# A change to a kernel

A Trainium2 kernel in raw Bass. Each change is traced through the code before it is run; then its result is given, and at the end why.

## The inputs

From the reference program:

~~~python
kernel_name = 'mk_xattn_ffn_d1_seqx_r2_94b504'
~~~

The reference program's inputs, by name, type and shape:

~~~text
x: float32 [32, 256, 512]
ctx_1024: float32 [32, 256, 512]
mask_BxS2_bf1: bool [32, 256]
mask_BxSxS2_bk0: bool [32, 256, 256]
L0_xattn_Wq: float32 [512, 512]
L0_xattn_Wk: float32 [512, 512]
L0_xattn_Wv: float32 [512, 512]
L0_xattn_Wo: float32 [512, 512]
L0_ffn_tile_sigs: float32 [8, 32]
L0_ffn_W: float32 [8, 512, 512]
L0_ffn_b: float32 [8, 512]
~~~

## The kernel

This version passes the check below. Parts that the changes do not touch are left out, as marked.

~~~python
from contextlib import ExitStack
import numpy as np
import concourse.bass as bass
from concourse import mybir
F32 = mybir.dt.float32
F32R = mybir.dt.float32r
I32 = mybir.dt.int32
U32 = mybir.dt.uint32
U8 = mybir.dt.uint8
U16 = mybir.dt.uint16
BF16 = mybir.dt.bfloat16
ALU = mybir.AluOpType
ACT = mybir.ActivationFunctionType
AX = mybir.AxisListType
P = 128
B, S, DM = 32, 256, 512
H, DH = 16, 32
KC = DM // P
# ... lines 19 to 26 left out
NE, DP = 8, 32
PB = P // B
NR = (S + NE * (PB - 1)) // PB
# ... lines 30 to 35 left out
def wait_alone(eng, sem, value, passed):
    wait(eng, sem, value)
    if not isinstance(value, int):
        eng.sem_inc(passed, 1)
def wait(eng, sem, value):
    if isinstance(value, int) and value <= 0:
        return
    eng.wait_ge(sem, value)
# ... lines 44 to 66 left out
        self.groups = B // nb
# ... lines 68 to 82 left out
class Short:
    def __init__(self):
        self.nb, self.c = 2, 4
# ... lines 86 to 92 stand in the diff
            return stack.enter_context(nc.sbuf_tensor(name, shape, dt))
        def sem(name):
            return top.enter_context(nc.semaphore(name))
        pS = top.enter_context(nc.psum_tensor("pS", [P, 2, 2 * 512], F32))
        pT = top.enter_context(nc.psum_tensor("pT", [P, 2, 512], F32))
        pA = top.enter_context(nc.psum_tensor("pA", [P, 2, 512], F32))
        ident = sb("ident", [P, P])
        neg_half = sb("neg_half", [P, 1])
        gather_rows = sb("gather_rows", [P, NR], I32)
        scatter_rows = sb("scatter_rows", [P, NR], I32)
# ... lines 103 to 113 stand in the diff
        w_hi["o"] = sb("wo_hi", [P, KC, DM], F32R, attn_stack)
        w_lo["o"] = sb("wo_lo", [P, KC, DM], F32R, attn_stack)
        FULL = f = Form(1, NBLKS)
        st = ExitStack()
# ... lines 118 to 124 left out
        f.x_sb = sb("x_f", [P, f.c, DM], F32, st)
# ... lines 126 to 129 left out
        f.bias = sb("bias_f", [P, f.c, f.nbk, BK], F32, st)
# ... lines 131 to 134 left out
        f.vd = sb("vd_f", [P, f.slots, H // 2, 2 * DH], F32, st)
        f.s_sb = sb("s_f", [P, f.nbk, H * BK], F32, st)
        f.row = sb("row_f", [P, 2, 4, H], F32, st)
        f.pt = sb("pt_f", [P, f.nbk, H // 2, P], F32, st)
# ... lines 139 to 145 stand in the diff
        SHORT = h = Short()
        st = ExitStack()
# ... lines 148 to 156 left out
        h.bias = sb("bias", [P, 2 * h.c, BK], F32, st)
# ... lines 158 to 165 left out
        h.x_sb = sb("x", [P, 2 * h.c, DM], F32, st)
# ... lines 167 to 170 left out
        h.row = sb("row", [P, h.c, 4, H], F32, st)
# ... lines 172 to 181 left out
        r1 = sb("r1", [P, 3, 2], F32, prep)
# ... lines 183 to 192 left out
        h.s_sb = sb("s", [P, h.c, H * BK], F32, st)
# ... lines 194 to 200 stand in the diff
        c_before, c_expert, c_first, c_upto, c_batch, c_pos = columns(choose, CHOOSE)
        c_slot, c_block = columns(slots, SLOTS)
        attn_stack.close()
        wf_hl = sb("wf_hl", [P, NE, 2 * KC * DM], F32R)
        FIRST_FREE, LATER_FREE, LAST_FREE = (0, 1, 2, 4, 5), (6, 7), (3,)
        wf_loaded = [sem(f"wf_loaded_{t}") for t in range(NE)]
        wf_hi_ready = [sem(f"wf_hi_ready_{t}") for t in range(NE)]
        wf_lo_pool = sem("wf_lo_pool")
        wf_lo_dve = sem("wf_lo_dve")
        wf_lo_ready = sem("wf_lo_ready")
        def part_of(t, n):
            return wf_hl[:, t, n * KC * DM:(n + 1) * KC * DM]
        def load_expert(sp, t):
            sp.dma_start(part_of(t, 1).bitcast(F32).rearrange("p (c n) -> p c n", c=KC),
                         wf[t].rearrange("(c p) n -> p c n", p=P)).then_inc(wf_loaded[t], 16)
        def expert_high(act, t):
            act.wait_ge(wf_loaded[t], 16)
            act.copy(part_of(t, 0), part_of(t, 1).bitcast(F32)).then_inc(wf_hi_ready[t], 1)
        def expert_low(eng, t, first=0, last=KC - 1):
            eng.wait_ge(wf_hi_ready[t], 1)
            part = slice(first * DM, (last + 1) * DM)
            return eng.tensor_tensor(part_of(t, 1)[:, part], part_of(t, 1)[:, part].bitcast(F32),
                                     part_of(t, 0)[:, part].bitcast(F32), ALU.subtract)
        mask_loaded = sem("mask_loaded")
# ... lines 225 to 232 left out
        wo_loaded = sem("wo_loaded")
# ... lines 234 to 236 left out
        w_lo_ready = {n: sem(f"w{n}_lo_ready") for n in "qkvo"}
        bias_loaded = sem("bias_loaded")
        pool_passed, dve_passed, sync_passed = sem("pool_passed"), sem("dve_passed"), sem("sync_passed")
# ... lines 240 to 242 left out
        rv = sem("route_vector")
        rp = sem("route_product")
        FOUND = 3 + 5
        MATCHED = FOUND + 10
# ... lines 247 to 274 left out
        y_stat_ready = sem("y_stat_ready")
# ... lines 276 to 281 stand in the diff
        xt_lo_ready = sem("xt_lo_ready")
# ... lines 283 to 318 left out
        all_a_drained = [sem(f"all_a_drained_{b}") for b in range(2)]
# ... lines 320 to 328 stand in the diff
                row = sp.snap(g * (c * P) + q * P) if not isinstance(g, int) else g * c * P + q * P
                if not (isinstance(g, int) and g == 0):
                    b, count = f.output_read(g - 1, q)
                    wait(sp, all_a_drained[b], count)
                sp.dma_start(f.x_sb[:, q, :], x[bass.ds(row, P), :]).then_inc(all_x_loaded[q], 16)
# ... lines 334 to 343 left out
            def load_mask(g):
                b0 = first_batch(g)
                wait_alone(sp, all_bias_ready, g * c, sync_passed)
                for n in range(f.nbk):
                    sp.dma_start(f.mask_u8[:, :, n, :],
                                 mask[f.first_block + n, :, bass.ds(b0, f.nb)].rearrange("p b q k -> p (b q) k"))\
                        .then_inc(all_mask_in, 16)
# ... lines 351 to 358 stand in the diff
                for q in range(c):
                    load_x(i, q)
# ... lines 361 to 367 stand in the diff
            sp.wait_ge(all_q_done, f.groups * KC)
            sp.wait_ge(all_v_done, f.groups * f.nt)
# ... lines 370 to 376 stand in the diff
                wait(pool, all_ctx_hi_ready, g + 1)
                pool.tensor_tensor(f.ctx_lo[:].rearrange("p c s k -> p s c k"), f.ctx_raw[:],
                                   f.ctx_hi[:].bitcast(F32).rearrange("p c s k -> p s c k"), ALU.subtract)\
                    .then_inc(all_ctx_lo_ready, 1)
            def rstd(g, q):
                n = g * c + q
                wait_alone(pool, all_mom_ready, n + 1, pool_passed)
                pool.tensor_scalar(f.rstd[:, q, 0:1], f.mom[:, q, 1:2], EPS, None, ALU.add).then_inc(all_var_ready, 1)
                pool.wait_ge(all_var_ready, n + 1)
                pool.tensor_tensor(f.rstd[:, q, 1:2], f.rstd[:, q, 0:1], neg_half[:], ALU.pow).then_inc(all_rstd_ready, 1)
                wait_alone(pool, all_rstd_ready, n + 1, pool_passed)
                pool.tensor_scalar(f.rstd[:, q, 2:3], f.mom[:, q, 0:1], f.rstd[:, q, 1:2], -1.0,
# ... lines 389 to 400 stand in the diff
                wait(pool, all_s_drained, g * (c * f.nbk))
                wait_alone(pool, all_pad_ready, g + 1, pool_passed)
                for q in range(c):
                    pool.tensor_scalar(f.bias[:, q].rearrange("p n k -> p (n k)"),
                                       f.mask_u8[:, q].rearrange("p n k -> p (n k)"),
                                       f.pad_big[:, q:q + 1], -BIG, ALU.mult, ALU.add).then_inc(all_bias_ready, 1)
# ... lines 407 to 418 left out
        def full_scalar(act, f):
# ... lines 420 to 465 left out
            def normalise(g, q):
                n = g * c + q
                wait(act, all_shift_ready, n + 1)
                wait(act, all_xt_done, n + 1 - c)
                act.activation(f.xn[:, q, :], f.x_sb[:, q, :], ACT.Identity, bias=f.rstd[:, q, 2:3],
                               scale=f.rstd[:, q, 1:2]).then_inc(all_xn_ready, 1)
# ... lines 472 to 490 left out
                    ot_high(i, q)
            group(0)
            with act.Fori(1, f.groups) as i:
                group(i)
            for t in FIRST_FREE + LATER_FREE + LAST_FREE:
                expert_high(act, t)
        def full_vector(dve, f):
            c = f.c
            dve.memset(f.kd[:], 0.0).then_inc(all_zeroed, 1)
            dve.memset(f.vd[:], 0.0).then_inc(all_zeroed, 1)
            def moments(g, q):
                n = g * c + q
                dve.wait_ge(all_x_loaded[q], 16 * g + 16)
                dve.bn_stats(f.stat[:, q, :], f.x_sb[:, q, :]).then_inc(all_stat_ready, 1)
# ... lines 505 to 507 left out
            def xt_low(g, q):
                dve.wait_ge(all_xt_hi_ready, g * c + q + 1)
                t = slice(q * P, (q + 1) * P)
                dve.tensor_tensor(f.xt_lo[:, :, t], pT[:, q % 2, :].rearrange("p (c n) -> p c n", c=KC),
                                  f.xt_hi[:, :, t].bitcast(F32), ALU.subtract).then_inc(all_t_drained[q % 2], 2)
            def mask_scores(i, q):
# ... lines 514 to 516 left out
                for k in range(f.nbk):
                    u = n * f.nbk + k
                    dve.wait_ge(all_s_done, u + 1)
                    ring = (q * f.nbk + k) % 2
# ... lines 521 to 532 left out
            def row_sums(i, q):
# ... lines 534 to 540 left out
                dve.reciprocal(f.row[:, q % 2, 3, :], f.row[:, q % 2, 2, :]).then_inc(all_inv_ready, 1)
            def o_scale(i, q):
# ... lines 543 to 547 left out
                dve.tensor_tensor(f.o_sb[:].rearrange("p (h e) -> p h e", h=H),
                                  pA[:, b, :].rearrange("p (h e) -> p h e", h=H),
                                  f.row[:, q % 2, 3, :].unsqueeze(2).broadcast_to([P, H, DH]), ALU.mult)\
                    .then_inc(all_a_drained[b], 1)
            def ot_low(i, q):
                dve.wait_ge(ot_hi_ready, i * c + q + 1)
                dve.tensor_tensor(f.ot_lo[:].rearrange("p c n -> p (c n)"), pT[:, q % 2, :],
                                  f.ot_hi[:].rearrange("p c n -> p (c n)").bitcast(F32), ALU.subtract)\
                    .then_inc(all_t_drained[q % 2], 2)
# ... lines 557 to 569 stand in the diff
            def group(i):
# ... lines 571 to 587 left out
        def full_tensor(pe, f):
# ... lines 589 to 643 left out
            def scores(i, q):
                for n in range(f.nbk):
                    u = (i * c + q) * f.nbk + n
                    ring = (q * f.nbk + n) % 2
                    wait(pe, all_s_drained, u - 1)
                    for m in range(KC):
# ... lines 650 to 653 left out
                        for g2 in range(2):
                            half = slice(g2 * 64, (g2 + 1) * 64)
# ... lines 656 to 712 left out
        def short_sync(sp, h):
# ... lines 714 to 720 left out
            def load_x(t):
                r = t % (2 * h.c)
                wait(sp, added, t + 1 - 2 * h.c)
                sp.dma_start(h.x_sb[:, r, :], x[t * P:(t + 1) * P, :]).then_inc(x_loaded[r], 16)
            def load_mask(g):
                b0 = h.nb * g
                wait(sp, bias_ready, h.c * g)
                sp.dma_start(h.mask_u8[:], mask[NBLKS - 1, :, b0:b0 + h.nb].rearrange("p b q k -> p (b q) k"))\
# ... lines 729 to 736 stand in the diff
            for c in range(KC):
# ... lines 738 to 752 left out
            load_x(2)
# ... lines 754 to 762 stand in the diff
                    g, q = divmod(t, h.c)
                    if q == 0 and g + 2 < h.groups:
# ... lines 765 to 772 left out
                    if t == h.tiles - 5:
                        sp.wait_ge(kt_done, h.groups)
                        sp.wait_ge(q_done, KC * h.groups)
                        sp.wait_ge(v_done, h.groups)
                        load_expert_set(sp, FIRST_FREE)
                    if t == h.tiles - 2:
                        sp.wait_ge(s_done, h.tiles)
                        sp.wait_ge(s_drained, h.tiles)
                        load_expert_set(sp, LATER_FREE)
                store_y(h.tiles - 2)
                sp.wait_ge(op_done, h.tiles)
# ... lines 784 to 790 stand in the diff
                pool.wait_ge(ctx_hi_ready, g + 1)
                pool.tensor_tensor(h.ctx_lo[:, g % 2].rearrange("p c s k -> p s c k"), h.ctx_raw[:],
                                   h.ctx_hi[:, g % 2].bitcast(F32).rearrange("p c s k -> p s c k"), ALU.subtract)\
# ... lines 794 to 799 left out
            def rstd(t):
# ... lines 801 to 803 left out
                pool.tensor_scalar(r[:, 0:1], h.mom[:, t % h.c, 1:2], EPS, None, ALU.add).then_inc(var_ready, 1)
                pool.wait_ge(var_ready, t + 1)
                pool.tensor_tensor(r[:, 1:2], r[:, 0:1], neg_half[:], ALU.pow).then_inc(rstd_ready, 1)
# ... lines 807 to 818 stand in the diff
                wait(pool, s_drained, h.c * (g - 1))
                pool.wait_ge(pad_ready, g + 1)
                for q in range(h.c):
                    pool.tensor_scalar(h.bias[:, (h.c * g + q) % (2 * h.c), :], h.mask_u8[:, q, :],
                                       h.pad_big[:, q:q + 1], -BIG, ALU.mult, ALU.add).then_inc(bias_ready, 1)
# ... lines 824 to 829 left out
            pool.memset(neg_half[:], -0.5).then_inc(half_set, 1)
# ... lines 831 to 835 left out
            mask_bias(0)
# ... lines 837 to 842 stand in the diff
                .then_inc(w_lo_ready["o"], 1)
            xt_low(1)
            normalise_p(0)
            def tiles():
                for t in range(h.tiles):
# ... lines 848 to 856 left out
                    if q == 1 and g + 2 < h.groups:
# ... lines 858 to 863 stand in the diff
                        ins.then_inc(wf_lo_pool, 1)
# ... lines 865 to 871 stand in the diff
                return pS[:, 1, b * 512:(b + 1) * 512]
            def ctx_high(g):
                act.wait_ge(ctx_loaded, 16 * h.nb * (g + 1))
                wait(act, v_done, g - 1)
                act.copy(h.ctx_hi[:, g % 2].rearrange("p c s k -> p s c k"), h.ctx_raw[:]).then_inc(ctx_hi_ready, 1)
            def xt_high(g):
                act.wait_ge(xt_loaded, 16 * (g + 1))
                wait(act, q_done, KC * g)
                for k in range(KC):
                    act.copy(h.xt_hi[:, k, :], h.xt_raw[:, k, :]).then_inc(xt_hi_ready, 1)
            def k_copy(g):
                act.wait_ge(k_done, g + 1)
                act.copy(h.k_sb[:], bank(0)).then_inc(q_drained[0], 1)
# ... lines 885 to 902 left out
            def q_copy(g, m):
                act.wait_ge(q_done, KC * g + m + 1)
                act.copy(h.qt[:, g % 2, m, :], bank(m % 2)).then_inc(q_drained[m % 2], 1)
            def exps(t):
# ... lines 907 to 909 left out
                act.activation(p, p, ACT.Exp, scale=h.rstd[:, t % h.c, 2:3]).then_inc(exp_ready, 1)
            def pt_copy(t):
                for b in range(2):
                    act.wait_ge(pt_done, 2 * t + b + 1)
                    act.copy(h.pt[:, 4 * b:4 * b + 4, :].rearrange("p r n -> p (r n)"), pT[:, b, :]).then_inc(p_copied, 1)
            def ot_high(t):
# ... lines 916 to 921 stand in the diff
            act.dma_start(sig[:], sigs_t).then_inc(chosen_loaded, 16)
            act.dma_start(pe_sb[:], pe_t).then_inc(chosen_loaded, 16)
            act.dma_start(choose[:], choose_d).then_inc(chosen_loaded, 16)
            act.dma_start(ident[:], ident_d).then_inc(ident_loaded, 16)
# ... lines 926 to 936 left out
            act.copy(w_hi["v"][:].rearrange("p c n -> p (c n)"), wv_raw[:]).then_inc(w_hi_ready["v"], 1)
# ... lines 938 to 949 left out
            def tiles():
                for t in range(h.tiles):
# ... lines 952 to 973 left out
                    if q == 2 and g + 2 < h.groups:
                        k_copy(g + 2)
# ... lines 976 to 984 stand in the diff
            def moments(t):
                r = t % (2 * h.c)
                dve.wait_ge(x_loaded[r], 16 * (t // (2 * h.c) + 1))
                dve.bn_stats(h.stat[:, t % 2, :], h.x_sb[:, r, :]).then_inc(stat_ready, 1)
# ... lines 989 to 991 left out
            def mask_scores(t):
# ... lines 993 to 1004 left out
                dve.scalar_tensor_tensor(p, h.row[:, t % h.c, 0, :].unsqueeze(2).broadcast_to([P, H, BK]), FLOOR, p,
                                         ALU.max, ALU.subtract).then_inc(shifted, 1)
            def row_sums(t):
                row = h.row[:, t % h.c]
                dve.wait_ge(exp_ready, t + 1)
                dve.tensor_reduce(row[:, 1, :], h.s_sb[:, t % h.c, :].rearrange("p (h k) -> p h k", h=H),
                                  AX.X, ALU.add).then_inc(sum_ready, 1)
                dve.wait_ge(sum_ready, t + 1)
                dve.tensor_scalar(row[:, 2, :], row[:, 1, :], TINY, None, ALU.max).then_inc(floored, 1)
                dve.wait_ge(floored, t + 1)
                dve.reciprocal(row[:, 3, :], row[:, 2, :]).then_inc(inv_ready, 1)
            def ot_low(t):
                dve.wait_ge(ot_hi_ready, t + 1)
                dve.tensor_tensor(h.ot_lo[:].rearrange("p c n -> p (c n)"), pA[:, 0, :],
                                  h.ot_hi[:].rearrange("p c n -> p (c n)").bitcast(F32), ALU.subtract)\
# ... lines 1020 to 1031 stand in the diff
            step = [0]
            def done(ins):
                step[0] += 1
                ins.then_inc(rv, 1)
                dve.wait_ge(rv, step[0])
            def low(n, raw):
                dve.wait_ge(w_hi_ready[n], 1)
                dve.tensor_tensor(w_lo[n][:].rearrange("p c n -> p (c n)"), raw[:],
                                  w_hi[n][:].rearrange("p c n -> p (c n)").bitcast(F32), ALU.subtract)\
                    .then_inc(w_lo_ready[n], 1)
            def low_part(n, raw, c):
                dve.wait_ge(w_hi_ready[n], c + 1)
                dve.tensor_tensor(w_lo[n][:, c, :], raw[:, c * DM:(c + 1) * DM], w_hi[n][:, c, :].bitcast(F32), ALU.subtract)\
                    .then_inc(w_lo_ready[n], 1)
# ... lines 1046 to 1086 left out
            done(dve.tensor_tensor(match[:, :, 1, :], match[:, :, 0, :], halves_wide(c_pos, PB * NR), ALU.mult))
            dve.wait_ge(mask_loaded, 16)
            dve.tensor_reduce(early[:], mask_early[:].rearrange("p k n -> p (k n)").bitcast(U32), AX.X, ALU.max)\
# ... lines 1090 to 1095 stand in the diff
            done(dve.tensor_copy(expert_of[:], started[:]))
            low("v", wv_raw)
            dve.wait_ge(early_sum, 1)
            dve.tensor_scalar(short_flag[:], pA[0:1, 1, 300:301], 0.0, None, ALU.is_equal).then_inc(flag_ready, 1)
# ... lines 1100 to 1127 left out
        def short_tensor(pe, h):
# ... lines 1129 to 1137 left out
            def project_k(g):
                pe.wait_ge(ctx_lo_ready, g + 1)
                dst = free_bank(0, 3 * g)
# ... lines 1141 to 1145 left out
            def transpose_k(g):
                dst = free_bank(1, 4 * g)
# ... lines 1148 to 1153 left out
            def project_q(g, m):
                if g > 0:
                    pe.wait_ge(xt_lo_ready, KC * (g + 1))
                dst = free_bank(m % 2, (3 * g + 1, 4 * g + 1, 3 * g + 2, 4 * g + 2)[m])
# ... lines 1158 to 1164 left out
            def project_v(g):
                dst = free_bank(1, 4 * g + 3)
# ... lines 1167 to 1171 left out
            def scores(t):
# ... lines 1173 to 1177 left out
                for m in range(KC):
                    for g2 in range(2):
                        half = slice(g2 * 64, (g2 + 1) * 64)
# ... lines 1181 to 1246 left out
            def tiles():
                for t in range(h.tiles):
# ... lines 1249 to 1264 left out
                    if q == 3 and g + 2 < h.groups:
                        transpose_k(g + 2)
                        project_q(g + 2, 0)
# ... lines 1268 to 1294 stand in the diff
                pool.wait_ge(y2_ready, j + 1)
                pool.indirect_dma_start(out, bass.IndirectOffsetOnAxis(ap=scatter_rows[:, j:j + 1], axis=0),
# ... lines 1297 to 1303 stand in the diff
                if j + R - 1 < NR:
                    gather(j + R - 1)
                scatter(j)
            for r in range(R):
# ... lines 1308 to 1381 stand in the diff
                for c in range(KC):
                    for m, (a, part) in enumerate(((hi, 0), (hi, 1), (lo, 0))):
                        o = (part * KC + c) * DM
                        w = wf_hl[:, bass.ds(e, 1), o:o + DM].rearrange("p a n -> p (a n)")
                        mm = pe.matmul(pA[:, r % 2, :], a[:, c * P:(c + 1) * P], w,
# ... lines 1387 to 1408 stand in the diff
                for r in range(3):
                    eng.wait_ge(x_loaded[r], 16)
                eng.wait_ge(ident_loaded, 16)
                eng.wait_ge(zeroed, 4)
                eng.wait_ge(bias_ready, SHORT.c)
                eng.wait_ge(mom_ready, 3)
                eng.wait_ge(scale_ready, 2)
                eng.wait_ge(ctx_lo_ready, 2)
                eng.wait_ge(xt_lo_ready, 2 * KC)
                eng.wait_ge(w_lo_ready["k"], KC)
                eng.wait_ge(w_lo_ready["q"], KC)
                eng.wait_ge(w_lo_ready["v"], 1)
                eng.wait_ge(w_lo_ready["o"], 1)
                eng.wait_ge(q_drained[0], 5)
                eng.wait_ge(q_drained[1], 5)
                eng.wait_ge(s_done, 2)
# ... lines 1425 to 1431 stand in the diff
                with eng.If(short == 1):
                    short_part()
                with eng.Else():
                    prologue_over(eng)
                    full_part(eng, FULL)
# ... lines 1437 to 1442 stand in the diff
                experts_gpsimd(pool)
# ... lines 1444 to 1455 left out
def position_table():
    pos = np.arange(S, dtype=np.float32)[:, None]
    div = np.exp(np.arange(0, DP, 2, dtype=np.float32) * np.float32(-np.log(10000.0) / DP))
    ang = (pos * div).astype(np.float32)
    pe = np.zeros((S, DP), np.float32)
# ... lines 1461 to 1466 stand in the diff
    slot = np.concatenate([PB * np.arange(NR) + i for i in range(PB)])
    place = np.stack([(p // B == i) for i in range(PB)]).astype(np.float32)
    upto = (np.arange(NE)[None, :] < np.arange(NE)[:, None]).astype(np.float32)
    rows = lambda v: np.broadcast_to(np.asarray(v, np.float32)[None, :], (P, len(v)))
# ... lines 1471 to 1475 left out
def kernel(**inputs):
# ... lines 1477 to 1484 left out
    rows = np.concatenate([np.arange(h * DH, (h + 1) * DH) for h in head_order])
    choose, slots, place = route_tables()
    arrays = {
        "x": a["x"].reshape(B * S, DM),
        "x_t": a["x"].reshape(B // 2, 2 * S, KC, P).transpose(0, 3, 2, 1),
        "ctx_t": ctx_t,
        "mask": mask,
# ... lines 1492 to 1498 stand in the diff
        "slots": slots,
# ... lines 1500 to 1512 left out
~~~

## The check

Each version is built for the chip and then run in the instruction-level simulator with its race detector on. The run must end, and the outputs must be finite and agree with the reference within bounds. A version can fail by a data race, a semaphore race, a deadlock, NaN or inf, wrong values, a read of memory that it has not written, or a refusal by the build. The simulator fills memory that was never written with NaN and refuses most reads of bytes that still belong to an earlier tile.

## Change 1, to the kernel above

~~~diff
--- before.py
+++ after.py
@@ -86,7 +86,8 @@
         self.groups = B // self.nb
         self.tiles = self.groups * self.c
 def kernel_program(nc, x, x_t, ctx_t, mask, pad, wq, wk, wv, wo, sigs_t, wf, bf, ident_d, choose_d, slots_d, place_d, pe_t, out):
-    x1 = nc.dram_tensor("x1_scratch", (B * S, DM + 2), F32, kind="Internal").ap()
+    y_rows = nc.dram_tensor("y_scratch", (B * S, DM), F32, kind="Internal").ap()
+    x_quarters = nc.dram_tensor("x_scratch", (KC * B, S, P), F32, kind="Internal").ap()
     top = ExitStack()
     with top:
         def sb(name, shape, dt=F32, stack=top):
@@ -103,11 +104,16 @@
         expert_of = sb("expert_of", [1, NR], I32)
         short_flag = sb("short_flag", [1, 1], I32)
         ones = sb("ones", [P, P])
+        expert_at = sb("expert_at", [P, 2], I32)
+        bias_at = sb("bias_at", [P, 2, DM])
         late_raw = ExitStack()
         wv_raw = sb("wv_raw", [P, KC * DM], F32, late_raw)
         wo_raw = sb("wo_raw", [P, KC * DM], F32, late_raw)
         late_raw.close()
-        bias_all = sb("bias_all", [P, NE, DM])
+        y_sb = sb("y", [P, 2, DM + 2])
+        y_biased = sb("y_biased", [P, 2, DM])
+        y_normal = sb("y_normal", [P, 2, DM])
+        sb("rest_of_late_raw", [P, DM])
         attn_stack = ExitStack()
         w_hi = {n: sb(f"w{n}_hi", [P, KC, DM], F32R, attn_stack) for n in "qkv"}
         w_lo = {n: sb(f"w{n}_lo", [P, KC, DM], F32R, attn_stack) for n in "qkv"}
@@ -139,7 +145,6 @@
         f.o_sb = sb("o_f", [P, DM], F32, st)
         f.ot_hi = sb("ot_hi_f", [P, KC, P], F32R, st)
         f.ot_lo = sb("ot_lo_f", [P, KC, P], F32R, st)
-        f.y_sb = sb("y_f", [P, 2, DM + 2], F32, st)
         f.y_stat = sb("y_stat_f", [P, 2, 6], F32, st)
         f.y_mom = sb("y_mom_f", [P, 2, 2], F32, st)
         st.close()
@@ -194,7 +199,6 @@
         h.pt = sb("pt", [P, H // 2, P], F32, st)
         h.ot_hi = sb("ot_hi", [P, KC, P], F32R, st)
         h.ot_lo = sb("ot_lo", [P, KC, P], F32R, st)
-        h.y_sb = sb("y", [P, 2, DM + 2], F32, st)
         h.y_stat = sb("y_stat", [P, 2, 6], F32, st)
         h.y_mom = sb("y_mom", [P, 2, 2], F32, st)
         st.close()
@@ -276,6 +280,8 @@
         y_mom_ready = sem("y_mom_ready")
         y_var_ready = sem("y_var_ready")
         y_ready = sem("y_ready")
+        y_biased_ready = sem("y_biased_ready")
+        y_normal_ready = sem("y_normal_ready")
         xt_hi_ready = sem("xt_hi_ready")
         y_stored = [sem(f"y_stored_{b}") for b in range(2)]
         xt_loaded = sem("xt_loaded")
@@ -320,9 +326,12 @@
         def load_expert_set(sp, experts):
             for t in experts:
                 load_expert(sp, t)
-        def load_bias(sp):
-            sp.dma_start(bias_all[:].rearrange("p t n -> p (t n)"),
-                         bf.rearrange("(a t) n -> a (t n)", a=1).broadcast_to([P, NE * DM])).then_inc(bias_loaded, 16)
+        def store_rows(sp, rows, batch, half, ring):
+            sp.dma_start(y_rows[rows, :], y_biased[:, ring, :]).then_inc(y_stored[ring], 16)
+            dst = x_quarters.rearrange("(i b) s f -> b s i f", i=KC)
+            sp.dma_start(dst[batch, half * P:(half + 1) * P] if isinstance(batch, int) else
+                         dst[batch, half * P:(half + 1) * P].rearrange("a s i f -> (a s) i f"),
+                         y_normal[:, ring, :].rearrange("p (i f) -> p i f", i=KC)).then_inc(y_stored[ring], 16)
         def full_sync(sp, f):
             c = f.c
             def load_x(g, q):
@@ -351,8 +360,9 @@
                 sp.dma_start(f.pad_u8[:], pad[:, bass.ds(b0, f.nb)].rearrange("p b q -> p (b q)")).then_inc(all_mask_in, 16)
             def store_y(i, q):
                 row = sp.snap(i * (c * P) + q * P) if not isinstance(i, int) else i * c * P + q * P
-                sp.wait_ge(y_ready, i * c + q + 1)
-                sp.dma_start(x1[bass.ds(row, P), :], f.y_sb[:, q % 2, :]).then_inc(y_stored[q % 2], 16)
+                sp.wait_ge(y_biased_ready, i * c + q + 1)
+                sp.wait_ge(y_normal_ready, i * c + q + 1)
+                store_rows(sp, bass.ds(row, P), i if isinstance(i, int) else bass.ds(i, 1), q, q)
             def group(i):
                 load_ctx(i)
                 load_mask(i)
@@ -361,7 +371,6 @@
                 for q in range(c):
                     store_y(i, q)
             group(0)
-            load_bias(sp)
             with sp.Fori(1, f.groups) as i:
                 group(i)
             sp.wait_ge(all_kt_done, f.groups * f.nt)
@@ -370,7 +379,7 @@
             sp.wait_ge(op_done, f.groups * c)
             load_expert_set(sp, FIRST_FREE + LATER_FREE + LAST_FREE)
             for b in range(2):
-                sp.wait_ge(y_stored[b], 16 * f.groups * c // 2)
+                sp.wait_ge(y_stored[b], 32 * f.groups * c // 2)
         def full_gpsimd(pool, f):
             c = f.c
             def ctx_low(g):
@@ -389,12 +398,17 @@
                                    ALU.mult, ALU.mult).then_inc(all_shift_ready, 1)
             def y_rstd(i, q):
                 n = i * c + q
-                y = f.y_sb[:, q % 2, :]
+                y = y_sb[:, q % 2, :]
                 wait_alone(pool, y_mom_ready, n + 1, pool_passed)
                 pool.tensor_copy(y[:, DM:DM + 1], f.y_mom[:, q % 2, 0:1])
                 pool.tensor_scalar(f.y_mom[:, q % 2, 1:2], f.y_mom[:, q % 2, 1:2], EPS, None, ALU.add).then_inc(y_var_ready, 1)
                 pool.wait_ge(y_var_ready, n + 1)
                 pool.tensor_tensor(y[:, DM + 1:DM + 2], f.y_mom[:, q % 2, 1:2], neg_half[:], ALU.pow).then_inc(y_ready, 1)
+                wait_alone(pool, y_ready, n + 1, pool_passed)
+                wait_alone(pool, y_stored[q], 32 * i, pool_passed)
+                pool.tensor_scalar(y_normal[:, q, :], y[:, 0:DM], y[:, DM:DM + 1], y[:, DM + 1:DM + 2],
+                                   ALU.subtract, ALU.mult).then_inc(y_normal_ready, 1)
+                pool.tensor_tensor(y_biased[:, q, :], y[:, 0:DM], bias_at[:, q, :], ALU.add).then_inc(y_biased_ready, 1)
             def mask_bias(g):
                 wait_alone(pool, all_mask_in, 16 * (f.nbk + 1) * (g + 1), pool_passed)
                 pool.tensor_scalar(f.pad_big[:], f.pad_u8[:], BIG, None, ALU.mult).then_inc(all_pad_ready, 1)
@@ -557,13 +571,13 @@
             def residual(i, q):
                 b, _ = f.output_read(i, q)
                 dve.wait_ge(op_done, i * c + q + 1)
-                wait(dve, y_stored[q % 2], 16 * (i * (c // 2) + q // 2))
-                dve.tensor_tensor(f.y_sb[:, q % 2, 0:DM], pA[:, b, :], f.x_sb[:, q, :], ALU.add).then_inc(all_a_drained[b], 1)
+                wait(dve, y_stored[q % 2], 32 * (i * (c // 2) + q // 2))
+                dve.tensor_tensor(y_sb[:, q % 2, 0:DM], pA[:, b, :], f.x_sb[:, q, :], ALU.add).then_inc(all_a_drained[b], 1)
             def y_moments(i, q):
                 n = i * c + q
                 b, count = f.output_read(i, q)
                 dve.wait_ge(all_a_drained[b], count)
-                dve.bn_stats(f.y_stat[:, q % 2, :], f.y_sb[:, q % 2, 0:DM]).then_inc(y_stat_ready, 1)
+                dve.bn_stats(f.y_stat[:, q % 2, :], y_sb[:, q % 2, 0:DM]).then_inc(y_stat_ready, 1)
                 wait(dve, y_ready, n - 1)
                 wait_alone(dve, y_stat_ready, n + 1, dve_passed)
                 dve.bn_aggr(f.y_mom[:, q % 2, :], f.y_stat[:, q % 2, :]).then_inc(y_mom_ready, 1)
@@ -729,8 +743,9 @@
                     .then_inc(mask_in, 16)
                 sp.dma_start(h.pad_u8[:], pad[:, b0:b0 + h.nb].rearrange("p b q -> p (b q)")).then_inc(mask_in, 16)
             def store_y(t):
-                sp.wait_ge(y_ready, t + 1)
-                sp.dma_start(x1[t * P:(t + 1) * P, :], h.y_sb[:, t % 2, :]).then_inc(y_stored[t % 2], 16)
+                sp.wait_ge(y_biased_ready, t + 1)
+                sp.wait_ge(y_normal_ready, t + 1)
+                store_rows(sp, slice(t * P, (t + 1) * P), t // 2, t % 2, t % 2)
             def load_w(raw, w, loaded, c):
                 sp.dma_start(raw[:, c * DM:(c + 1) * DM], w[c * P:(c + 1) * P, :]).then_inc(loaded, 16)
             load_ctx(0)
@@ -754,9 +769,6 @@
             def tiles():
                 for t in range(3, 2 * h.c):
                     load_x(t)
-                sp.wait_ge(w_lo_ready["v"], 1)
-                sp.wait_ge(w_lo_ready["o"], 1)
-                load_bias(sp)
                 each_tile()
             def each_tile():
                 for t in range(h.tiles):
@@ -784,7 +796,7 @@
                 load_expert_set(sp, LAST_FREE)
                 store_y(h.tiles - 1)
                 for b in range(2):
-                    sp.wait_ge(y_stored[b], 16 * h.tiles // 2)
+                    sp.wait_ge(y_stored[b], 32 * h.tiles // 2)
             return tiles
         def short_gpsimd(pool, h):
             def ctx_low(g):
@@ -807,12 +819,18 @@
                 pool.wait_ge(rstd_ready, t + 1)
                 pool.tensor_scalar(r[:, 2:3], r[:, 1:2], -SCALE, None, ALU.mult).then_inc(scale_ready, 1)
             def y_rstd(t):
-                y, m = h.y_sb[:, t % 2, :], h.y_mom[:, t % 2, :]
+                y, m = y_sb[:, t % 2, :], h.y_mom[:, t % 2, :]
                 pool.wait_ge(y_mom_ready, t + 1)
-                pool.tensor_copy(y[:, DM:DM + 1], m[:, 0:1])
                 pool.tensor_scalar(m[:, 1:2], m[:, 1:2], EPS, None, ALU.add).then_inc(y_var_ready, 1)
-                pool.wait_ge(y_var_ready, t + 1)
-                pool.tensor_tensor(y[:, DM + 1:DM + 2], m[:, 1:2], neg_half[:], ALU.pow).then_inc(y_ready, 1)
+                pool.wait_ge(y_var_ready, 2 * t + 1)
+                pool.tensor_tensor(y[:, DM + 1:DM + 2], m[:, 1:2], neg_half[:], ALU.pow).then_inc(y_var_ready, 1)
+                pool.wait_ge(y_var_ready, 2 * t + 2)
+                pool.tensor_scalar(y[:, DM:DM + 1], m[:, 0:1], y[:, DM + 1:DM + 2], -1.0, ALU.mult, ALU.mult)\
+                    .then_inc(y_ready, 1)
+            def add_bias(t):
+                wait(pool, y_stored[t % 2], 32 * (t // 2))
+                pool.tensor_tensor(y_biased[:, t % 2, :], y_sb[:, t % 2, 0:DM], bias_at[:, t % 2, :], ALU.add)\
+                    .then_inc(y_biased_ready, 1)
             def mask_bias(g):
                 pool.wait_ge(mask_in, 32 * (g + 1))
                 pool.tensor_scalar(h.pad_big[:], h.pad_u8[:], BIG, None, ALU.mult).then_inc(pad_ready, 1)
@@ -837,6 +855,10 @@
             pool.wait_ge(half_set, 1)
             rstd(0)
             rstd(1)
+            pool.wait_ge(rv, MATCHED + 1)
+            for n in range(2):
+                pool.indirect_dma_start(bias_at[:, n, :], None, bf,
+                                        bass.IndirectOffsetOnAxis(ap=expert_at[:, n:n + 1], axis=0)).then_inc(bias_loaded, 16)
             pool.wait_ge(w_hi_ready["o"], 1)
             pool.tensor_tensor(w_lo["o"][:].rearrange("p c n -> p (c n)"), wo_raw[:],
                                w_hi["o"][:].rearrange("p c n -> p (c n)").bitcast(F32), ALU.subtract)\
@@ -858,6 +880,10 @@
                         ctx_low(g + 2)
                     if q == 2 and g + 2 < h.groups:
                         xt_low(g + 2)
+                    if t == 2:
+                        pool.wait_ge(bias_loaded, 32)
+                    if t >= 2:
+                        add_bias(t - 2)
                     if t == h.tiles - 2:
                         for c in range(KC):
                             ins = expert_low(pool, 0, c, c)
@@ -865,7 +891,9 @@
                 expert_low(pool, 1, 0, 0)
                 expert_low(pool, 1, 1, 1).then_inc(wf_lo_pool, 1)
                 y_rstd(h.tiles - 2)
+                add_bias(h.tiles - 2)
                 y_rstd(h.tiles - 1)
+                add_bias(h.tiles - 1)
             return tiles
         def short_scalar(act, h):
             def bank(b):
@@ -916,6 +944,12 @@
                 act.wait_ge(pv_done, t + 1)
                 wait(act, op_done, t)
                 act.copy(h.ot_hi[:].rearrange("p c n -> p (c n)"), pA[:, 0, :]).then_inc(ot_hi_ready, 1)
+            def y_normalise(t):
+                y = y_sb[:, t % 2, :]
+                act.wait_ge(y_ready, t + 1)
+                wait(act, y_stored[t % 2], 32 * (t // 2))
+                act.activation(y_normal[:, t % 2, :], y[:, 0:DM], ACT.Identity, bias=y[:, DM:DM + 1],
+                               scale=y[:, DM + 1:DM + 2]).then_inc(y_normal_ready, 1)
             def w_high(n, raw, loaded, c):
                 act.wait_ge(loaded, 16)
                 act.copy(w_hi[n][:, c, :], raw[:, c * DM:(c + 1) * DM]).then_inc(w_hi_ready[n], 1)
@@ -976,9 +1010,14 @@
                     if q == 3 and g + 2 < h.groups:
                         kt_copy(g + 2)
                         q_copy(g + 2, 0)
+                    if t >= 2:
+                        y_normalise(t - 2)
                     if t == h.tiles - 2:
                         expert_high(act, 1)
-                for t in (4, 5, 6, 7, 3):
+                y_normalise(h.tiles - 2)
+                expert_high(act, 4)
+                y_normalise(h.tiles - 1)
+                for t in (5, 6, 7, 3):
                     expert_high(act, t)
             return tiles
         def short_vector(dve, h):
@@ -1020,12 +1059,13 @@
                     .then_inc(ot_lo_ready, 1)
             def residual(t):
                 dve.wait_ge(op_done, t + 1)
-                wait(dve, y_stored[t % 2], 16 * (t // 2))
-                dve.tensor_tensor(h.y_sb[:, t % 2, 0:DM], pA[:, 1, :], h.x_sb[:, t % (2 * h.c), :], ALU.add)\
+                wait(dve, y_normal_ready, t - 1)
+                wait(dve, y_biased_ready, t - 1)
+                dve.tensor_tensor(y_sb[:, t % 2, 0:DM], pA[:, 1, :], h.x_sb[:, t % (2 * h.c), :], ALU.add)\
                     .then_inc(added, 1)
             def y_moments(t):
                 dve.wait_ge(added, t + 1)
-                dve.bn_stats(h.y_stat[:, t % 2, :], h.y_sb[:, t % 2, 0:DM]).then_inc(y_stat_ready, 1)
+                dve.bn_stats(h.y_stat[:, t % 2, :], y_sb[:, t % 2, 0:DM]).then_inc(y_stat_ready, 1)
                 wait(dve, y_ready, t - 1)
                 dve.wait_ge(y_stat_ready, t + 1)
                 dve.bn_aggr(h.y_mom[:, t % 2, :], h.y_stat[:, t % 2, :]).then_inc(y_mom_ready, 1)
@@ -1090,6 +1130,7 @@
                 .then_inc(early_max, 1)
             moments(0)
             moments(1)
+            done(dve.tensor_scalar(expert_at[:], r1[:, 1, :], float(2 * NE), None, ALU.add))
             done(dve.tensor_tensor(expert_f[:], c_block[0:1, :].unsqueeze(2).broadcast_to([1, NR, NE - 1]),
                                    starts[0:1, 1:NE].unsqueeze(1).broadcast_to([1, NR, NE - 1]), ALU.is_ge))
             done(dve.tensor_reduce(started[:], expert_f[:], AX.X, ALU.add))
@@ -1268,27 +1309,36 @@
                 project_o(h.tiles - 1)
             return tiles
         R = 6
-        xg = sb("xg", [P, R, DM + 2])
-        xb = sb("xb", [P, 2, DM])
-        xn2 = sb("xn2", [P, 2, DM])
+        xq = sb("xq", [P, R, DM])
+        yg = sb("yg", [P, R, DM])
+        x2t = sb("x2t", [P, 2, DM])
         x2_hi = sb("x2_hi", [P, 2, DM], F32R)
         x2_lo = sb("x2_lo", [P, 2, DM], F32R)
         y2 = sb("y2", [P, 3, DM])
-        xb_ready = sem("xb_ready")
         gathered = [sem(f"gathered_{r}") for r in range(R)]
-        xn2_ready = sem("xn2_ready")
-        x2t_done = sem("x2t_done")
+        EACH_TURN = 16 + 16 * PB
+        x2t_ready = sem("x2t_ready")
         x2_hi_ready = sem("x2_hi_ready")
         x2_lo_ready = sem("x2_lo_ready")
         f_done = sem("f_done")
         y2_ready = sem("y2_ready")
         scattered = [sem(f"scattered_{r}") for r in range(R)]
+        def experts_sync(sp):
+            def gather_quarters(j):
+                r = j % R
+                wait(sp, x2t_ready, j + 1 - R)
+                for n in range(PB):
+                    s = sp.value_load(gather_rows[n * B:n * B + 1, j:j + 1], min_val=0, max_val=S - 1)
+                    sp.dma_start(xq[:, r, n * P:(n + 1) * P],
+                                 x_quarters[:, bass.ds(s, 1), :].rearrange("p a f -> p (a f)")).then_inc(gathered[r], 16)
+            for j in range(NR):
+                gather_quarters(j)
         def experts_gpsimd(pool):
             last_row = pool.to_reg(B * S - 1)
             def gather(j):
                 r = j % R
                 wait(pool, y2_ready, j + 1 - R)
-                pool.indirect_dma_start(xg[:, r, :], None, x1,
+                pool.indirect_dma_start(yg[:, r, :], None, y_rows,
                                         bass.IndirectOffsetOnAxis(ap=gather_rows[:, j:j + 1], axis=0))\
                     .then_inc(gathered[r], 16)
             def scatter(j):
@@ -1297,7 +1347,7 @@
                                         y2[:, j % 3, :], None, bounds_check=last_row, oob_is_err=False)\
                     .then_inc(scattered[j % R], 16)
             for b in range(2):
-                pool.wait_ge(y_stored[b], 16 * SHORT.tiles // 2)
+                pool.wait_ge(y_stored[b], 32 * SHORT.tiles // 2)
             for j in range(R - 1):
                 gather(j)
             for j in range(NR):
@@ -1308,74 +1358,55 @@
                 pool.wait_ge(scattered[r], 16 * len(range(r, NR, R)))
         def experts_scalar(act):
             def high(j):
-                act.wait_ge(x2t_done, j + 1)
+                act.wait_ge(x2t_ready, j + 1)
                 wait(act, f_done, j - 1)
-                act.copy(x2_hi[:, j % 2, :], pT[:, j % 2, :]).then_inc(x2_hi_ready, 1)
+                act.copy(x2_hi[:, j % 2, :], x2t[:, j % 2, :]).then_inc(x2_hi_ready, 1)
             for j in range(NR):
                 high(j)
         def experts_vector(dve):
-            def add_bias(j):
-                e = dve.value_load(expert_of[0:1, j:j + 1], min_val=0, max_val=NE - 1)
-                dve.tensor_tensor(xb[:, j % 2, :], xg[:, j % R, 0:DM],
-                                  bias_all[:, bass.ds(e, 1), :].rearrange("p a n -> p (a n)"), ALU.add)\
-                    .then_inc(xb_ready, 1)
-            def normalise(j):
+            def transpose(j):
                 r = j % R
-                wait(dve, x2t_done, j - 1)
-                dve.wait_ge(gathered[r], 16 * (j // R) + 16)
-                dve.tensor_scalar(xn2[:, j % 2, :], xg[:, r, 0:DM], xg[:, r, DM:DM + 1], xg[:, r, DM + 1:DM + 2],
-                                  ALU.subtract, ALU.mult).then_inc(xn2_ready, 1)
+                dve.wait_ge(gathered[r], EACH_TURN * (j // R) + EACH_TURN)
+                wait(dve, x2_lo_ready, j - 1)
+                dve.transpose(x2t[:, j % 2, :].rearrange("p (c g b) -> p c g b", c=KC, g=PB),
+                              xq[:, r, :].rearrange("p (g c a) -> p c g a", g=PB, c=KC)).then_inc(x2t_ready, 1)
             def low(j):
                 dve.wait_ge(x2_hi_ready, j + 1)
-                dve.tensor_tensor(x2_lo[:, j % 2, :], pT[:, j % 2, :], x2_hi[:, j % 2, :].bitcast(F32), ALU.subtract)\
+                dve.tensor_tensor(x2_lo[:, j % 2, :], x2t[:, j % 2, :], x2_hi[:, j % 2, :].bitcast(F32), ALU.subtract)\
                     .then_inc(x2_lo_ready, 1)
             def finish(j):
                 dve.wait_ge(f_done, j + 1)
                 if j >= 3:
                     dve.wait_ge(scattered[(j - 3) % R], 16 * ((j - 3) // R) + 16)
-                dve.wait_ge(xb_ready, j + 1)
-                dve.tensor_tensor(y2[:, j % 3, :], pA[:, j % 2, :], xb[:, j % 2, :], ALU.add).then_inc(y2_ready, 1)
-            dve.wait_ge(bias_loaded, 16)
+                dve.tensor_tensor(y2[:, j % 3, :], pA[:, j % 2, :], yg[:, j % R, :], ALU.add).then_inc(y2_ready, 1)
             dve.wait_ge(wf_lo_pool, 2)
             dve.wait_ge(wf_lo_dve, 2)
             dve.sem_inc(wf_lo_ready, 3)
             expert_low(dve, 4)
             expert_low(dve, 5)
-            normalise(0)
-            normalise(1)
+            transpose(0)
+            transpose(1)
             expert_low(dve, 6)
             low(0)
-            add_bias(0)
             for j in range(NR):
                 if j + 1 < NR:
                     low(j + 1)
                 if j + 2 < NR:
-                    normalise(j + 2)
+                    transpose(j + 2)
                 if j == 0:
                     expert_low(dve, 7)
                     expert_low(dve, 3).then_inc(wf_lo_ready, NE - 3)
                 finish(j)
-                if j + 1 < NR:
-                    add_bias(j + 1)
         def experts_tensor(pe):
             def at(k, n):
-                return R * k + n, n % R, k + n // R
-            def is_block(k, n):
-                return not isinstance(k, int) or 0 <= R * k + n < NR
-            def transpose(k, n):
-                j, r, turn = at(k, n)
-                pe.wait_ge(xn2_ready, j + 1)
-                wait(pe, x2_lo_ready, j - 1)
-                for c in range(KC):
-                    mm = pe.transpose(pT[:, r % 2, c * P:(c + 1) * P], xn2[:, r % 2, c * P:(c + 1) * P], ident[:])
-                mm.then_inc(x2t_done, 1)
+                return R * k + n, n % R
             def expert(k, n):
-                j, r, turn = at(k, n)
+                j, r = at(k, n)
                 e = pe.value_load(expert_of[0:1, bass.ds(j, 1)], min_val=0, max_val=NE - 1)
                 pe.wait_ge(wf_lo_ready, e + 1)
                 return e
             def product(k, n, e):
-                j, r, turn = at(k, n)
+                j, r = at(k, n)
                 wait(pe, y2_ready, j - 1)
                 pe.wait_ge(x2_lo_ready, j + 1)
                 hi, lo = x2_hi[:, r % 2, :], x2_lo[:, r % 2, :]
@@ -1387,22 +1418,14 @@
                                        start=(c == 0 and m == 0), stop=(c == KC - 1 and m == 2))
                 mm.then_inc(f_done, 1)
             def body(k, n):
-                first = isinstance(k, int) and R * k + n == 0
-                if first:
-                    transpose(k, n + 1)
-                if is_block(k, n):
-                    e = expert(k, n)
-                if is_block(k, n + 1) and not first:
-                    transpose(k, n + 1)
-                if is_block(k, n):
-                    product(k, n, e)
-            turns = (NR - 5 - 1) // R
-            for n in range(-1, R):
+                product(k, n, expert(k, n))
+            turns = NR // R
+            for n in range(R):
                 body(0, n)
             with pe.Fori(1, turns) as k:
                 for n in range(R):
                     body(k, n)
-            for n in range(NR + 1 - R * turns):
+            for n in range(NR - R * turns):
                 body(turns, n)
         with nc.Block() as block:
             def prologue_over(eng):
@@ -1425,7 +1448,8 @@
                 eng.wait_ge(shifted, 2)
                 eng.wait_ge(exp_ready, 1)
                 eng.wait_ge(p_ready, 1)
-                eng.wait_ge(rv, MATCHED + 7)
+                eng.wait_ge(rv, MATCHED + 8)
+                eng.wait_ge(bias_loaded, 32)
             def either(eng, short_part, full_part):
                 eng.wait_ge(flag_ready, 1)
                 short = eng.value_load(short_flag[0:1, 0:1], min_val=0, max_val=1)
@@ -1437,6 +1461,7 @@
             @block.sync
             def _(sp):
                 either(sp, short_sync(sp, SHORT), full_sync)
+                experts_sync(sp)
             @block.gpsimd
             def _(pool):
                 either(pool, short_gpsimd(pool, SHORT), full_gpsimd)
@@ -1461,6 +1486,9 @@
     pe[:, 0::2] = np.sin(ang)
     pe[:, 1::2] = np.cos(ang)
     return np.ascontiguousarray(pe.T)
+def quarter_rows():
+    c, i, n = np.meshgrid(np.arange(KC), np.arange(KC), np.arange(DH), indexing="ij")
+    return (P * i + DH * c + n).reshape(-1)
 def route_tables():
     p = np.arange(P)
     before = (p[:, None] < p[None, :]).astype(np.float32)
@@ -1492,7 +1520,7 @@
         "pad": pad,
         "wq": a["L0_xattn_Wq"][rows].T, "wk": a["L0_xattn_Wk"][rows].T, "wv": a["L0_xattn_Wv"].T, "wo": a["L0_xattn_Wo"].T,
         "sigs_t": a["L0_ffn_tile_sigs"].T,
-        "wf": a["L0_ffn_W"].transpose(0, 2, 1),
+        "wf": a["L0_ffn_W"].transpose(0, 2, 1)[:, quarter_rows(), :],
         "bf": a["L0_ffn_b"],
         "ident": np.eye(P, dtype=np.float32),
         "choose": choose,
~~~

### Trace

1. Hunks in order.
- Scratch: `x1` becomes `y_rows` [8192,512] and `x_quarters` [128,256,128].
- SBUF top level: adds `expert_at` and `bias_at` before `late_raw`; after `late_raw.close()`, `bias_all` becomes `y_sb`, `y_biased`, `y_normal`, `rest_of_late_raw`.
- `f.y_sb` and `h.y_sb` go; semaphores `y_biased_ready`, `y_normal_ready` come.
- `load_bias` becomes `store_rows`, two DMAs on `y_stored[ring]`; totals become 32 per tile.
- Full path: `y_rstd` also makes `y_normal` and `y_biased`; residual waits are rescaled.
- Short path: `y_rstd` is reordered, `add_bias` is on Pool, `y_normalise` on ScalarE, residual waits change.
- Prologue: `expert_at` computed, two indirect bias loads, `rv` limit +8, `bias_loaded` 32.
- Experts: the sync queue gathers quarters, VectorE transposes 32x32 blocks, the PE loop is simplified, `wf` rows are permuted.

2. `y_stored`. Each store adds 16+16 on ring b. At t=0 the wait is 0; at t=2, 32; at t=31, 32*15=480; the end asks 32*32//2=512, which is 16 tiles per ring. Could a later store fill an earlier count? The store of t needs both ready semaphores at t+1, and their producers wait `y_stored[t % 2], 32 * (t // 2)` first. All increments issued before are therefore required, so no partial count passes. The full path has c=2 (S/P), so `32 * i` in `y_rstd` equals `32 * (i * (c // 2) + q // 2)`. Closed.

3. Short `y_sb` reuse. Residual(t) overwrites ring t%2, last read by tile t-2. It waits `y_normal_ready, t - 1` and `y_biased_ready, t - 1`, which cover that tile's readers on Pool and ScalarE. Residual(2) needs count 1; Pool issues `add_bias(0)` and ScalarE `y_normalise(0)` in trip t=2. Whether the VectorE, PE and Pool trips meet there without a cycle depends on omitted tile lines. The bias and scale semantics hold: bias = mean * rstd * -1, scale = rstd, waited by `y_ready`. `y_var_ready` goes 1, 2 at t=0 and 3, 4 at t=1, matching `2 * t + 1` and `2 * t + 2`.

4. Who owned the bytes beneath the new top-level tensors? `late_raw` opens at some address A and holds `wv_raw` and `wo_raw`, each KC*DM*4 = 4*512*4 = 8192 bytes, so A to A+16384. It closes, and the space is allocated again from A. Formerly `bias_all` took NE*DM*4 = 8*512*4 = 16384, exactly the same range, so nothing later could land on the raw weights.
Now: `y_sb` 2*514*4 = 4112; `y_biased` 4096, to 8208; `y_normal` 4096, to 12304; `sb("rest_of_late_raw", [P, DM])` 512*4 = 2048, to 14352. The filler ends 2032 bytes short of A+16384. Padding starts to 32 bytes would add only 16 or so.

5. What stands at A+14352? The next allocation is `w_hi = {n: sb(f"w{n}_hi", ...) for n in "qkv"}`, whose first is `wq_hi`. Counted without that padding, its first 2032 bytes, elements 0 to 507 of `w_hi["q"][:, 0, :]`, share A+14352 to A+16384 with `wo_raw`. That part of `wo_raw` is at its offset 6160 to 8192, i.e. columns 4 to 511 of chunk c=3.

6. Are the two lifetimes disjoint? `wo_raw` is filled by a DMA counted on `wo_loaded`, then read whole by `pool.tensor_tensor(w_lo["o"]..., wo_raw[:], ...)` in the prologue, after `rstd(1)` and after the new bias gathers. `w_hi["q"]` chunk 0 is written by ScalarE in `w_high`, `act.copy(w_hi[n][:, c, :], raw[...])`, which itself waits only for its own loaded semaphore. It is read by every `project_q`; the last one comes before `q_done` reaches KC * groups, far into the tiles. So the q weights must survive the whole attention part, while `wo_raw` must survive until the Pool subtraction. If the q copy falls between the DMA and the Pool read, `wo_raw` is damaged; if the DMA comes after it, the q weights are damaged. Only a q copy after Pool's read of `wo_raw` would be harmless. That is not how the prologue stands: `prologue_over` asks for `w_lo_ready["q"]` at KC alongside `w_lo_ready["o"]`, `scores` tiles are also done there, and nothing printed makes `w_high` of q wait for `w_lo_ready["o"]`.

7. Does anything order the DMA into `wo_raw` against the ScalarE copy or the PE reads? `w_high` waits only `loaded`, the q raw load's semaphore. The issuing line of the wo load is left out. No printed wait ties it to q, since the old layout needed none. The Trainium skill (DMA: Bandwidth & Descriptors) says only a full completion semaphore orders a DMA with what depends on it. The Pool read of `wo_raw` waits `w_hi_ready["o"]`, which does not order the q copy behind the DMA into `wo_raw`. The finding is an unordered write on shared bytes, with damaged weights behind it.

8. Do the other overlaps close? `y_sb` lies in `wv_raw`, and its first write, residual(0), needs `op_done`, so it needs the o and v weights already split. `y_biased` and `y_normal` follow that. `bias_at` and `expert_at` stand before `late_raw`, so the early bias DMA hits no raw weight.

9. Expert gather. EACH_TURN = 16+64 = 80; for block 0 the wait is 80, for block 6 it is 160. Sync's block 6 waits `x2t_ready` 1, Pool's block 6 waits `y2_ready` 1; both come after VectorE passed 80, so counts do not mix. `yg` is read in `finish(j)`, behind the same VectorE wait. `xq` reuse is closed by `x2t_ready`. Both sides of the attention end on sync with `y_stored` full, before `experts_sync` reads `x_quarters`.

10. Transpose mapping. The partition of `xq` is 32i+b and its column is (g,c,a). Each 32x32 block lands at partition 32i+a, column (c,g,b), hence feature 128i+32c+a for chunk c, which is what `quarter_rows` gives. `x2t` ring: transpose(j+2) waits `x2_lo_ready` j+1, and low follows high. `x2_lo` is covered through `x2_hi_ready`, whose copy waits `f_done`. NR = 280/4 = 70, turns = 11, tail 4 blocks: 66+4 = 70. All operands are in SBUF for VectorE, 32 divides both dims.

11. `pool.wait_ge(rv, MATCHED + 1)` should cover `expert_at`; the preceding steps are partly left out, so this stays undecided.

12. Weighing: the stores, gathers and transpose hold up. The short filler does not: about 2 KiB of `wo_raw` lie on `wq_hi`, both in use in the prologue, with no printed ordering. Wrong values would follow, but the race detector meets the unordered accesses first. The forecast is a data race.

Verdict before the run: it fails with a data race (chance of passing: 9 in 100).

### Result

The version failed with a data race.

~~~text
RaceCondition: Single-core race (core 0)
WRITE(wq_hi) without proper synchronization with prior op WRITE(wo_raw) that updates wo_loaded to 16, but this WRITE only waited on wo_loaded >= 0. The prior op is SDMA packets on HWDGE queue of SP (qSPDynamicHW) engines 0,1,2,3,4,5,6,7,8,9,10,11,12,13,14,15 (#21 on engine 0).
Prior Instruction I-74 :  SP DMACopy out=[dt.float32@wo_raw_set:[[2048, 128], [512, 4], [1, 512]]] in=[dt.float32@in_wo_set:[[512, 128], [65536, 4], [1, 512]]] queue=qSPDynamicHW mode=Copy oob_is_err=True cce_op=AluOpType.bypass single_packet=False ant_dge_precooked=True  update:S[wo_loaded]+=16
Current Instruction I-6717 : ACT TensorCopy wait:S[wq_loaded_0]>=16 out=[dt.float32r@wq_hi_set:[[2048, 128], [1, 512]]] in=[dt.float32@wq_raw_set:[[2048, 128], [1, 512]]]  update:S[wq_hi_ready]++1
~~~

## Trying a fix

Steps 4 to 6 found this: the filler `rest_of_late_raw` ends about 2 KiB early. The message's ACT write of `wq_hi`, waiting only on `wq_loaded_0`, meets SP's DMA into `wo_raw`, which raises `wo_loaded` to 16. A repair can keep `wq_hi` beyond both raw weights.

~~~diff
--- before.py
+++ after.py
@@ -114,5 +114,5 @@
         y_biased = sb("y_biased", [P, 2, DM])
         y_normal = sb("y_normal", [P, 2, DM])
-        sb("rest_of_late_raw", [P, DM])
+        sb("rest_of_late_raw", [P, 2 * DM - 4])
         attn_stack = ExitStack()
         w_hi = {n: sb(f"w{n}_hi", [P, KC, DM], F32R, attn_stack) for n in "qkv"}
~~~

The four tensors now take 4112 + 4096 + 4096 + 4080 = 16384 bytes, so `wq_hi` starts past `wo_raw`; start padding could only move it further. About 2 KiB more is needed. Stores, gathers and the transpose count out. The left-out `rv` steps and the value in `expert_at` remain a risk, as does a second fault hidden by this early race. A pass is likely. Chance of passing: 80 in 100.

The patched version stopped with an error in the simulator.

~~~text
RuntimeError: Attempt to update semaphore #239 gathered_0 but it's being used by a software dma
~~~

### A second try, on top of the first

The first fault is gone: this run got past the `wq_hi` race and stops at `gathered_0`, which the overlap had hidden. Pool's `indirect_dma_start` into `yg`, a software DMA, and SP's four `dma_start` calls into `xq`, hardware DMAs, all increment `gathered[r]`; change 1 added SP's line, and the simulator refuses the mixture. Step 9 checked only the total of 80. SP's DMAs need counters of their own. Counting on from #239, the declarations through `scattered` end at #255, likely the last of 256, so six new semaphores would likely not fit. Six of `wf_loaded` are raised by SP alone and stand at 16 on either path once loaded. They can carry 64 per turn from there, if SP first waits for 16, so that no quarter increment fills ScalarE's wait for a weight load.

~~~diff
--- before.py
+++ after.py
@@ -1317,5 +1317,6 @@
         y2 = sb("y2", [P, 3, DM])
         gathered = [sem(f"gathered_{r}") for r in range(R)]
-        EACH_TURN = 16 + 16 * PB
+        EACH_TURN = 16 * PB
+        quarters_in = [wf_loaded[t] for t in FIRST_FREE + LATER_FREE[:1]]
         x2t_ready = sem("x2t_ready")
         x2_hi_ready = sem("x2_hi_ready")
@@ -1331,5 +1332,7 @@
                     s = sp.value_load(gather_rows[n * B:n * B + 1, j:j + 1], min_val=0, max_val=S - 1)
                     sp.dma_start(xq[:, r, n * P:(n + 1) * P],
-                                 x_quarters[:, bass.ds(s, 1), :].rearrange("p a f -> p (a f)")).then_inc(gathered[r], 16)
+                                 x_quarters[:, bass.ds(s, 1), :].rearrange("p a f -> p (a f)")).then_inc(quarters_in[r], 16)
+            for r in range(R):
+                sp.wait_ge(quarters_in[r], 16)
             for j in range(NR):
                 gather_quarters(j)
@@ -1367,5 +1370,5 @@
             def transpose(j):
                 r = j % R
-                dve.wait_ge(gathered[r], EACH_TURN * (j // R) + EACH_TURN)
+                dve.wait_ge(quarters_in[r], 16 + EACH_TURN * (j // R) + EACH_TURN)
                 wait(dve, x2_lo_ready, j - 1)
                 dve.transpose(x2t[:, j % 2, :].rearrange("p (c g b) -> p c g b", c=KC, g=PB),
@@ -1377,4 +1380,5 @@
             def finish(j):
                 dve.wait_ge(f_done, j + 1)
+                dve.wait_ge(gathered[j % R], 16 * (j // R) + 16)
                 if j >= 3:
                     dve.wait_ge(scattered[(j - 3) % R], 16 * ((j - 3) // R) + 16)
~~~

`gathered` is now Pool's alone, 16 per turn, awaited in `finish` before `yg` is read. SP's counters give 80 for turn 0 and 144 for turn 1, and their reuse follows VectorE's wait through `x2t_ready`. The increments come after the counted weight loads, so ScalarE's wait for 16 stays sound. No semaphore is added. The risks are a left-out use of `wf_loaded` and a further fault in the expert part, whose gathers have not yet run through. Chance of passing: 77 in 100.

The patched version passed the check.

The run confirms the filler and the split of `gathered`, tested together and not on a chip. Both faults are cured. SP's first quarter gather now also waits for six weight loads. "Step 9 checked only the total of 80" is false: it also checked 160 for block 6 and the order of reuse. That the numbers from #239 run upwards, so that six new semaphores would not fit, is a guess about allocation.

## Why change 1 failed

The first rule is one of space and order: a compute engine's write meant to come after a DMA on the same bytes must be ordered after that DMA's completion, for which the DMA page of the Trainium skill gives the full completion increment as the sign that the data has landed. Before the change `bias_all` took 8 × 512 × 4 = 16384 bytes, exactly the range of the two raw weights, and so kept the attention weights off them.

The runs showed a second rule, the simulator's: a semaphore in use by a software DMA, issued from GpSimd, may not be updated by a hardware DMA, issued from SP. Before the change only Pool's gathers raised these counters, by 16 per turn.

On a chip the overlap would do harm, and which harm depends on timing: a late DMA spoils the q weights, and a q copy landing between the DMA and Pool's subtraction spoils `wo_raw`. The values were not run. What a chip does with the mixed counter no run shows.

The trace in hindsight. The forecast was right, and by the real cause of the first failure. Steps 4 and 5 decided it, and steps 6 and 7 named the ScalarE copy and the DMA that the message pairs.

The trace missed the second fault. Step 9 added 16 and 64 into one count of 80 and found that the counts do not mix, but did not ask which kind of DMA raises them. Step 12's "the stores, gathers and transpose hold up" is therefore false for the gathers.

Step 2 is false in its counts: "at t=31, 32*15=480; the end asks 32*32//2=512, which is 16 tiles per ring". `SHORT` has 32/2 = 16 groups of 4, so 64 tiles: the last wait is 32 × 31 = 992 at t=63, and the end asks 1024, 32 tiles per ring. The closure still holds.

Step 7 rested partly on the unprinted issue of the `wo_raw` load; the message settles that doubt. Steps 3 and 11 were left open on left-out lines; the patched version's pass shows no fault there.

To carry over. When a tensor that reused a closed stack's range is replaced by several smaller ones and a filler, add up their bytes against the whole old range. If they fall short, check which long-lived tensor now starts inside it and whether its writer waits for the old tensor's DMA and readers. When a second queue joins a semaphore, check the kind of DMA as well as the total.
